# A change to a kernel

A Trainium2 kernel in raw Bass. Each change is traced through the code before it is run; then its result is given, and at the end why.

## The inputs

From the reference program:

~~~python
kernel_name = 'mk_gnn_resnorm_d1_gnn_r8_727a1e'
~~~

The reference program's inputs, by name, type and shape:

~~~text
x: float32 [12500, 128]
src: int32 [212500]
dst: int32 [212500]
edge_attr_16: float32 [212500, 16]
L0_gnn_ee_w1: float32 [16, 128]
L0_gnn_ee_b1: float32 [128]
L0_gnn_ee_g1: float32 [128]
L0_gnn_ee_bb1: float32 [128]
L0_gnn_ee_w2: float32 [128, 128]
L0_gnn_ee_b2: float32 [128]
L0_gnn_mlp_w1: float32 [128, 128]
L0_gnn_mlp_b1: float32 [128]
L0_gnn_mlp_g1: float32 [128]
L0_gnn_mlp_bb1: float32 [128]
L0_gnn_mlp_w2: float32 [128, 128]
L0_gnn_mlp_b2: float32 [128]
L0_gnn_mlp_g2: float32 [128]
L0_gnn_mlp_bb2: float32 [128]
~~~

## The kernel

This version passes the check below. Parts that the changes do not touch are left out, as marked.

~~~python
from contextlib import ExitStack
import numpy as np
import concourse.bass as bass
from concourse import mybir
F32, F32R, I32, BF16 = mybir.dt.float32, mybir.dt.float32r, mybir.dt.int32, mybir.dt.bfloat16
ALU = mybir.AluOpType
ACT = mybir.ActivationFunctionType
AX_X = mybir.AxisListType.X
P = 128
N, E, D, ED = 12500, 212500, 128, 16
EPS = 1e-5
GROUP_TILES = 8
GROUP_EDGES = GROUP_TILES * P
# ... lines 14 to 19 stand in the diff
SPLITS = 3
BLOCKS = 100
LIST = 20
LISTS = BLOCKS // LIST
LIST_COLS = LIST * NARROW
GATHER = (6, 5, 5, 5)
STREAMS = len(GATHER)
GATHER_AT = (0, 6, 11, 16, 21)
DENSE = 11
SETS = (DENSE + 1) // 2
MATCHES = ((0, 4), (4, 8), (8, DENSE))
PACKS_AT = (0, 4, 8, 11, 14, 17, LIST)
MIXED_TILES = GATHER_AT[-1] + DENSE
ROUNDS_ALL = -(-N // NARROW)
NT = -(-(N + WINDOW) // 32) * 32
NO_NODE = 1 << 20
PAIR = 2
PARTS = 4
BODY = 4
BODIES = GROUPS // BODY
# ... lines 40 to 48 left out
PER = 4
MIXED = TILES // MIXED_TILES
MIXED_BODIES = MIXED // 2
# ... lines 52 to 57 stand in the diff
BASES = DENSE_AT + MIXED * DENSE
RING = 3
GAP = 7712
STRIDE = NT + GAP
# ... lines 62 to 65 left out
def wait(engine, semaphore, value):
    if isinstance(value, int) and value <= 0:
        return
    engine.wait_ge(semaphore, value)
def build(nc, a):
    with ExitStack() as ctx:
        def sb(name, shape, dt=F32):
            return ctx.enter_context(nc.sbuf_tensor(name, shape, dt))
        def sem(name):
            return ctx.enter_context(nc.semaphore(name))
        table = sb("table", [P, 2, STRIDE])
        flat = table[:].rearrange("p k n -> p (k n)")
        taken = [NT, STRIDE + NT]
        def carve(k, cols, parts=P):
            taken[k] += cols
            assert taken[k] <= (k + 1) * STRIDE
            return flat[0:parts, taken[k] - cols:taken[k]]
# ... lines 83 to 87 left out
        column_sums = carve(0, 1)
        gram1 = carve(0, ED)
        gram = carve(0, P)
# ... lines 91 to 97 stand in the diff
        src_low = flat[:, NT:NT + DENSE * MIXED]
        assert NT + DENSE * MIXED <= SPLIT_AT
        h_split = flat[:, SPLIT_AT:SPLIT_AT + BLOCKS * SPLITS * D // 2].bitcast(BF16)
        rows = carve(1, 4 * GROUP_TILES * D).rearrange("p (s n) -> p s n", s=4)
# ... lines 102 to 107 stand in the diff
        near_rows = carve(1, GATHER_AT[-1] * D).rearrange("p (t d) -> p t d", d=D)
        low_match = carve(1, 2 * DENSE * P // 2).bitcast(BF16).rearrange("p (v t n) -> p v t n", v=2, t=DENSE)
        near_onehot = carve(1, 2 * GATHER[0] * NEAR).rearrange("p (s t w) -> p s t w", s=2, w=NEAR)
# ... lines 111 to 114 left out
        rel = sb("rel", [P, ALL_TILES])
# ... lines 116 to 120 left out
        ones_bf = sb("ones_bf", [P, P], BF16)
# ... lines 122 to 129 left out
        colvec = sb("colvec", [P, 7])
        mean_row = sb("mean_row", [1, ED])
        mean_col = sb("mean_col", [ED, 1])
# ... lines 133 to 146 stand in the diff
        counts = counts_even[:], counts_odd
        list_from = sb("list_from_sb", [P, LISTS])
        keys = sb("keys", [P, 2, LISTS, DENSE])
# ... lines 150 to 153 left out
        iota = summed[:, 0, 0:WINDOW]
        quarters = summed[:, 0, 0:D]
        key = summed[:].rearrange("p k n -> p (k n)")[:, D:D + DENSE * MIXED]
        ln = sb("ln", [P, 8 * PER * 3])
        center = sb("center_sb", [P, P])
        src_dense = spare[:, 2 * DENSE * MIXED:3 * DENSE * MIXED].bitcast(I32)
# ... lines 160 to 177 stand in the diff
        with nc.Block() as block:
            @block.sync
            def _(sp):
# ... lines 181 to 184 left out
                def reload(s, i):
                    sp.wait_ge(gram_done, i * GRAM_SLOTS + (s + 1 - GRAM_SLOTS))
# ... lines 187 to 189 left out
                sp.dma_start(table[0:MIXED, 1, 0:MIXED_EDGES].bitcast(I32), a["dst_mixed"]).then_inc(groups_in, 16)
                sp.dma_start(dst_i, a["dst_tiles"]).then_inc(dst_in, 16)
# ... lines 192 to 197 left out
            def _(act):
# ... lines 199 to 207 left out
                for k, n in enumerate(("ee_b2", "mlp_b1", "mlp_g1", "mlp_bb1", "mlp_b2", "mlp_g2", "mlp_bb2")):
                    act.dma_start(colvec[:, k:k + 1], a[n].rearrange("(d o) -> d o", o=1)).then_inc(weights_in, 16)
# ... lines 210 to 238 stand in the diff
                pool.memset(ones_bf[:], 1.0).then_inc(cleared, 1)
                pool.memset(table[:, 0, 0:NT], 0.0).then_inc(cleared, 1)
                pool.wait_ge(base_ready, 2)
                pool.memset(table[:, 1, 0:NT], 0.0).then_inc(cleared, 1)
            @block.tensor
            def _(pe):
                def gram_slot(n, s, i):
                    pe.wait_ge(gram_in[s], 16 * (i + 1))
                    for b in range(GRAM_BLOCKS):
                        mm = pe.matmul(ps[:, 0, 0:P + 1], gram_rows[:, s, b, 0:P], gram_rows[:, s, b, :],
                                       start=(n == 0 and b == 0), stop=True, skip_group_check=True)
                    mm.then_inc(gram_done, 1)
                pe.wait_ge(ones_set, 1)
                for s in range(GRAM_SLOTS):
                    gram_slot(s, s, 0)
                with pe.Fori(1, GRAM_BODIES) as i:
                    for s in range(GRAM_SLOTS):
# ... lines 256 to 263 stand in the diff
                pe.wait_ge(weights_in, 16 * WEIGHTS)
                pe.matmul(ps[0:1, 1, 0:ED], column_sums, fold[:], start=True, stop=True)
# ... lines 266 to 277 left out
                pe.matmul(ps[:, 0, 0:1], ee_shift[0:1, :], ones[0:1, 0:1], start=True, stop=True).then_inc(pe_step, 1)
            @block.vector
            def _(dve):
                steps = [0]
                def link(ins):
                    steps[0] += 1
                    ins.then_inc(step, 1)
# ... lines 285 to 316 stand in the diff
                dve.tensor_scalar(wide[:, 2:3], wide[:, 1:2], -1.0, 1.0, ALU.mult, ALU.add).then_inc(spread, 1)
# ... lines 318 to 336 stand in the diff
                link(dve.tensor_copy(column_sums, ps[:, 0, P:P + 1]))
                dve.wait_ge(pe_step, 1)
# ... lines 339 to 343 left out
                link(dve.tensor_tensor(cov[:], cov1[:], ps[0:ED, 5, 0:ED], ALU.subtract))
                dve.wait_ge(pe_step, 3)
                link(dve.tensor_tensor(prod[:, 0, :], ps[0:ED, 6, 0:D], ee_w1, ALU.mult))
                link(dve.tensor_scalar(prod[:, 1, :], ee_w1, mean_col[:, 0:1], None, ALU.mult))
                dve.wait_ge(pe_step, 4)
                dve.tensor_copy(ps[:, 5, 0:WINDOW], iota)
                dve.wait_ge(root_ready, 1)
                link(dve.reciprocal(bnrow[:, 0, :], bnrow[:, 2, :]))
                link(dve.tensor_tensor(bnrow[:, 1, :], bnrow[:, 0, :], rowvec[:, 1, :], ALU.mult))
                link(dve.tensor_tensor(bnrow[:, 2, :], ps[:, 7, D:2 * D], rowvec[:, 0, :], ALU.add))
                link(dve.tensor_tensor(bnrow[:, 3, :], rowvec[:, 0, :], bnrow[:, 2, :], ALU.subtract))
# ... lines 355 to 360 left out
                link(dve.tensor_scalar(ee_w1high, ee_w1f, low_rows[:, 1:2], None, ALU.mult))
                dve.tensor_tensor(ee_w1parts[:], ee_w1f, ee_w1high.bitcast(F32), ALU.subtract)
# ... lines 363 to 371 stand in the diff
            sem(n) for n in ("matched", "listed", "list_kept", "packed", "splits_summed", "folded", "dense_added", "keyed",
# ... lines 373 to 379 stand in the diff
        def open_round(windows):
            with nc.Block() as block:
                @block.gpsimd
                def _(pool):
                    for s in round_sems:
                        pool.sem_clear(s)
                @block.vector
                def _(dve):
                    at = 0
                    for first, last, views, width in windows:
                        dve.tensor_scalar(base_i[:, at:at + last - first], base[0:1, first:last], float(width), float(N),
                                          ALU.add, ALU.min)
                        for view in views:
                            dve.tensor_scalar(view, view, -float(width), None, ALU.add)
# ... lines 394 to 439 stand in the diff
                    def load(i, s):
                        for part in range(PARTS):
                            sp.dma_start(ea[part * PAIR * ED:(part + 1) * PAIR * ED, s, :],
                                         a["edges_t"][:, bass.ds((i * 2 + s) * 2 * GROUP_COLS, 2 * GROUP_COLS)]
                                         ).then_inc(ea_in[s], 16)
                    load(0, 0)
                    load(0, 1)
                    with sp.Fori(1, BODIES) as i:
                        for s in range(2):
                            sp.wait_ge(parts_done, i * BODY + (2 * s - 2))
                            load(i, s)
                @block.scalar
                def _(act):
                    def high(i, u):
                        if u % 2 == 0:
                            act.wait_ge(ea_in[u // 2], 16 * PARTS * (i + 1))
# ... lines 456 to 466 stand in the diff
                        wait(pool, features_done, i * BODY + (u - 1))
                        pool.wait_ge(high_done, i * BODY + u + 1)
# ... lines 469 to 484 stand in the diff
                        body(i)
                    body(BODIES - 1, last=True)
                @block.tensor
                def _(pe):
                    def features(g, u):
                        wait(pe, clamped, g - 1)
                        pe.wait_ge(parts_done, g + 1)
                        for pair in range(GROUP_TILES // PAIR):
                            mm = pe.matmul(ps[:, 2 * (u % 2) + pair // 2, (pair % 2) * PAIR * D:(pair % 2 + 1) * PAIR * D],
                                           ea_parts[:, u % 2, pair * P:(pair + 1) * P], ee_w1parts[:],
# ... lines 495 to 525 stand in the diff
        dense_rel = in_units[:, :, GATHER_AT[-1]:]
        x_in, h_out = ([sem(f"{n}{s}") for s in range(4)] for n in ("x_in", "h_out"))
        nodes_in, wide_iota_in, bits = sem("nodes_in"), sem("wide_iota_in"), sem("bits")
        projected, h_half, h_ready, h_kept, turned, h_copied = (
            sem(n) for n in ("projected", "h_half", "h_ready", "h_kept", "turned", "h_copied"))
        high_kept, rest_ready, mid_kept, low_kept = (
            sem(n) for n in ("high_kept", "rest_ready", "mid_kept", "low_kept"))
# ... lines 533 to 539 left out
        def over_chunks(engine, step_of, slots=2):
# ... lines 541 to 569 left out
        with nc.Block() as block:
            @block.sync
            def _(sp):
                def load(c, s, n):
                    wait(sp, h_ready, c - 3)
                    sp.dma_start(stage_x[:, s % 4, 0:n], a["x_t"][:, bass.ds(c * CHUNK, n)]).then_inc(x_in[s % 4], 16)
# ... lines 576 to 578 left out
                sp.dma_start(wide_iota, a["iota"]).then_inc(wide_iota_in, 16)
# ... lines 580 to 583 left out
            def _(pe):
                def project(c, s, n):
                    wait(pe, h_half, c - 3)
                    pe.matmul(ps[:, s % 4, 0:n], ee_w2[:], table[:, 0, bass.ds(c * CHUNK, n)], start=True, stop=True
                              ).then_inc(projected, 1)
                def turn_h(c, s, n):
                    pe.wait_ge(h_ready, c + 1)
                    pe.wait_ge(edge_made, 2)
                    wait(pe, high_kept, c - 3)
                    wait(pe, rest_ready, c - 3)
                    turn(pe, 4 + s % 4, staged_h[:, s % 4, :], CHUNK).then_inc(turned, 1)
                pe.matmul(ps[:, 7, 0:1], ee_w2[:], shift_col[:], start=True, stop=True).then_inc(edge_made, 1)
                lagging(pe, [project, between, turn_h], slots=8)
            @block.vector
            def _(dve):
                def combine(c, s, n):
                    dve.wait_ge(projected, c + 1)
                    wait(dve, turned, c - 3)
                    wait(dve, h_kept, c - 3)
# ... lines 603 to 612 left out
                def rest(c, s, n):
                    dve.wait_ge(high_kept, c + 1)
                    wait(dve, low_kept, c - 3)
                    dve.tensor_tensor(in_blocks(rests[s % 4]), in_blocks(ps[:, 4 + s % 4, :]), splits_of(c, 0),
# ... lines 617 to 626 stand in the diff
                dense_base = base[:, DENSE_AT:].rearrange("p (s t) -> p s t", t=DENSE)
                for j in range(STREAMS):
# ... lines 629 to 646 left out
            def _(act):
                def keep(c, s, n):
                    act.wait_ge(h_ready, c + 1)
                    act.copy(table[:, 0, bass.ds(c * CHUNK, n)], staged_h[:, s % 4, 0:n]).then_inc(h_kept, 1)
                def copy_rows(c, s, n):
                    act.wait_ge(turned, c + 1)
                    wait(act, h_out[s % 4], uses(c, s % 4, 4))
                    act.copy(staged_rows[:, s % 4, :], ps[:, 4 + s % 4, :]).then_inc(h_copied, 1)
                    act.copy(splits_of(c, 0), in_blocks(ps[:, 4 + s % 4, :])).then_inc(high_kept, 1)
                lagging(act, [keep, between, copy_rows], slots=8)
        LIST_BANKS, PACK_BANKS = (1, 2, 3), (5, 7)
# ... lines 658 to 664 left out
        with nc.Fori(0, rounds):
            open_round([(GROUPS, SPAN_AT, gathered_rel, NEAR),
                        (SPAN_AT, DENSE_AT, [dense_rel], NARROW)])
            with nc.Block() as block:
# ... lines 669 to 681 left out
                def _(pool):
# ... lines 683 to 690 left out
                    def body(i):
                        for v in range(2):
                            pool.wait_ge(idx_in[v], 16 * (i + 1))
                            for u in range(STREAMS):
                                gather((i * 2 + v) * STREAMS + u, u, v)
# ... lines 696 to 699 left out
                def _(pe):
                    def list_set(s, v, c, k):
# ... lines 702 to 704 left out
                        for t in set_of(k):
                            mm = pe.matmul(ps[:, LIST_BANKS[p % RING], (t % 2) * LIST_COLS:(t % 2 + 1) * LIST_COLS],
                                           low_match[:, v, t, :], match[:, t, :], start=True, stop=True)
                        mm.then_inc(listed, 1)
                    def pack(s, v, c, k):
# ... lines 710 to 714 left out
                        for b in range(PACKS_AT[k], PACKS_AT[k + 1]):
                            j = c * LIST + b
                            mm = pe.matmul(ps[:, PACK_BANKS[v], 0:SPLITS * D], counts[(v * LISTS + c) % 2][:, b, :],
# ... lines 718 to 721 left out
                    def sums(s, u):
# ... lines 723 to 726 left out
                        for t in range(GATHER[u]):
                            mm = pe.matmul(ps[:, 4 + 2 * (u % 2), 0:NEAR], near_rows[:, GATHER_AT[u] + t, :],
# ... lines 729 to 734 left out
                    def body(i, first=False, last=False):
                        for v in range(2):
                            s = i * 2 + v
                            late = 1 if last and v else 0
                            for c in range(LISTS):
                                for k in range(SETS):
                                    list_set(s, v, c, k)
                                    if c:
                                        pack(s, v, c - 1, k)
                                    elif not (first and v == 0):
                                        pack(s - 1, 1 - v, LISTS - 1, k)
                                if late <= c < STREAMS:
                                    sums(s, c - late)
                                if c == 1 and not (first and v == 0):
                                    fold(s - 1, 1 - v)
# ... lines 750 to 758 left out
                def _(act):
# ... lines 760 to 769 left out
                    def body(i):
                        for v in range(2):
                            for c in range(LISTS):
                                for k in range(SETS):
                                    keep_set(i * 2 + v, v, c, k)
# ... lines 775 to 807 left out
                    def add_window(s, u, denses):
                        g = s * STREAMS + u
                        at = dve.value_load(base_i[0:1, bass.ds(g, 1)], min_val=0, max_val=N)
                        dve.wait_ge(sums_done, g + 1)
                        wait(dve, added, g)
                        wait(dve, dense_added, denses)
                        here = table[:, 0, bass.ds(at, NEAR)]
                        dve.tensor_tensor(here, here, ps[:, 4 + 2 * (u % 2), 0:NEAR], ALU.add).then_inc(added, 1)
# ... lines 816 to 852 left out
                    def body(i, first=False, last=False):
                        for v in range(2):
                            unit(i * 2 + v, v, first and v == 0, last and v == 1)
# ... lines 856 to 897 left out
        made, stats, ready, bn_root = ([sem(f"{n}{k}") for k in range(2)]
# ... lines 899 to 965 left out
        with nc.Block() as block:
# ... lines 967 to 989 left out
            def _(pe):
                def center_rows(c, s, n):
                    pe.wait_ge(residual, c + 1)
                    wait(pe, normed, c - (BANKS - 1))
                    for k in range(PER):
                        mm = pe.matmul(ps[0:n // PER, s, k * D:(k + 1) * D], summed[:, s % 2, k:n:PER], center[:],
# ... lines 996 to 1020 left out
            def _(act):
                def relu(c, s, n):
                    wait(act, residual, c - 3)
                    act.activation(staged_relu[:, s % 4, 0:n], y2[:, bass.ds(c * CHUNK, n)], ACT.Relu,
                                   bias=bn_col[:, 1, 3:4], scale=bn_col[:, 1, 1:2]).then_inc(relu2, 1)
                def square(c, s, n):
                    q = n // PER
                    act.wait_ge(centered, c + 1)
                    wait(act, measured, c - 3)
# ... lines 1030 to 1036 left out
def kernel(x, src, dst, edge_attr_16, L0_gnn_ee_w1, L0_gnn_ee_b1, L0_gnn_ee_g1, L0_gnn_ee_bb1, L0_gnn_ee_w2,
# ... lines 1038 to 1041 left out
    def laid(v):
        return np.ascontiguousarray(v)
    padded = TILES * P
    x, src, dst, edges = (np.asarray(v) for v in (x, src, dst, edge_attr_16))
    src_p = np.zeros(padded, src.dtype)
    src_p[:E] = src
    dst_p = np.full(padded, NO_NODE, dst.dtype)
# ... lines 1049 to 1055 stand in the diff
    w1bd = np.zeros((PARTS, PAIR, ED, PAIR, D), w1.dtype)
    for q in range(PAIR):
        w1bd[:, q, :, q] = w1
# ... lines 1059 to 1061 left out
    eye = np.eye(P, dtype=np.float32)
    arrays = {
        "x": laid(x), "x_t": laid(x.T),
# ... lines 1065 to 1071 stand in the diff
                        .reshape(PAIR * ED, TILES // PAIR * P)),
        "ee_w1bd": laid(w1bd.reshape(P, PAIR * D)), "low_rows": laid(low.reshape(P, 2)),
        "ee_w1": laid(w1), "ee_w2": laid(L0_gnn_ee_w2),
# ... lines 1075 to 1079 left out
        "ident": eye, "center": laid(eye - np.float32(1.0 / D)), "iota": laid(np.tile(np.arange(LIST_COLS, dtype=np.float32), (P, 1))),
        "block_mask": laid(np.kron(np.eye(P // ED, dtype=np.float32), np.ones((ED, ED), np.float32))),
        "fold": laid(np.tile(np.eye(ED, dtype=np.float32), (P // ED, 1))),
# ... lines 1083 to 1090 left out
~~~

## The check

Each version is built for the chip and then run in the instruction-level simulator with its race detector on. The run must end, and the outputs must be finite and agree with the reference within bounds. A version can fail by a data race, a semaphore race, a deadlock, NaN or inf, wrong values, a read of memory that it has not written, or a refusal by the build. The simulator fills memory that was never written with NaN and refuses most reads of bytes that still belong to an earlier tile.

## Change 1, to the kernel above

~~~diff
--- before.py
+++ after.py
@@ -14,6 +14,8 @@
 GROUPS = -(-E // GROUP_EDGES)
 TILES = GROUPS * GROUP_TILES
 WINDOW = 96
+SLIM = 16
+QUARTERS = 4
 NEAR = 64
 NARROW = 11
 SPAN = 104
@@ -52,6 +54,8 @@
 NEAR_GROUPS = STREAMS * MIXED
 MIXED_EDGES = MIXED_TILES * P
 ROW_GROUPS = MIXED_TILES // GROUP_TILES
+GROUP_SETS = GROUP_TILES // QUARTERS
+ROW_ENDS = MIXED_TILES + ROW_GROUPS + STREAMS + 1
 ALL_TILES = TILES
 SPAN_AT = GROUPS + NEAR_GROUPS
 DENSE_AT = SPAN_AT + MIXED
@@ -91,7 +95,9 @@
         rowvec = carve(0, 3 * D).rearrange("p (k d) -> p k d", k=3)
         bnrow = carve(0, 5 * D).rearrange("p (k d) -> p k d", k=5)
         block_mask = carve(0, P)
-        dst_i = carve(0, ALL_TILES).bitcast(I32)
+        tile_base = carve(0, ALL_TILES)
+        dst_i = tile_base.bitcast(I32)
+        group_place = carve(0, GROUPS * GROUP_SETS)
         ones = carve(0, P)
         ee_shift = carve(0, D)
         ee_w1 = carve(0, D, ED)
@@ -102,6 +108,12 @@
         onehot = carve(1, 2 * GROUP_TILES * WINDOW).rearrange("p (s t w) -> p s t w", s=2, w=WINDOW)
         stage_x = carve(1, 4 * CHUNK).rearrange("p (s n) -> p s n", s=4)
         spare = stage_x.rearrange("p s n -> p (s n)")
+        taken[1] = STRIDE + NT
+        edge_rows = carve(1, 2 * GROUP_TILES * (D + 1)).rearrange("p (s t w) -> p s t w", s=2, w=D + 1)
+        slim_onehot = carve(1, 2 * GROUP_TILES * SLIM).rearrange("p (s t w) -> p s t w", s=2, w=SLIM)
+        tile_sums = carve(1, 2 * GROUP_SETS * D).rearrange("p (s k d) -> p s k d", s=2, d=D)
+        tile_counts = carve(1, 2 * GROUP_SETS * P // 2).bitcast(BF16).rearrange("p (s k d) -> p s k d", s=2, d=P)
+        group_placing = carve(1, 2 * GROUP_SETS * WINDOW).rearrange("p (s k w) -> p s k w", s=2, w=WINDOW)
         taken[1] = STRIDE + NT
         gram_rows = carve(1, GRAM_SLOTS * GRAM_BLOCKS * (P + 1)).rearrange("p (s b w) -> p s b w", s=GRAM_SLOTS, w=P + 1)
         taken[1] = STRIDE + NT
@@ -133,14 +145,13 @@
         cov = sb("cov", [ED, ED])
         cov1 = sb("cov1", [ED, ED])
         prod = sb("prod", [ED, 2, D])
-        least = sb("least", [MIXED, ROW_GROUPS])
-        most = sb("most", [MIXED, ROW_GROUPS])
-        least_mixed = sb("least_mixed", [MIXED, STREAMS + DENSE + 1])
-        most_mixed = sb("most_mixed", [MIXED, STREAMS + DENSE + 1])
+        least = sb("least", [MIXED, ROW_ENDS])
+        most = sb("most", [MIXED, ROW_ENDS])
+        turned_ends = sb("turned_ends", [MIXED, QUARTERS, MIXED_TILES // QUARTERS])
         base = sb("base", [P, BASES])
         base_i = sb("base_i", [1, max(GROUPS, DENSE_AT - GROUPS)], I32)
         place = sb("place", [P, MIXED])
-        place_col = sb("place_col_sb", [P, 1])
+        place_col = sb("place_col_sb", [P, 2])
         wide = sb("wide", [P, 4])
         rounds_i = sb("rounds_i", [1, 1], I32)
         counts_even = sb("counts_even", [P, LIST, P], BF16)
@@ -160,18 +171,19 @@
         ln_squares, ln_root, ln_rstd = (ln[:, m * 8 * PER:(m + 1) * 8 * PER].rearrange("p (s k) -> p s k", s=8) for m in range(3))
         bits_of = [spare[:, k * DENSE * MIXED:(k + 1) * DENSE * MIXED].bitcast(I32) for k in range(2)]
         counts_flat = counts_even[:].rearrange("p b w -> p (b w)")
-        halves = counts_flat[:, 0:2 * (GROUP_TILES // 2) * WINDOW].rearrange("p (s t w) -> p s t w", s=2, w=WINDOW)
         rests = [summed[:, 0, :], summed[:, 1, :], counts_flat[:, 0:2 * CHUNK].bitcast(F32),
                  counts_flat[:, 2 * CHUNK:4 * CHUNK].bitcast(F32)]
         ps = ctx.enter_context(nc.psum_tensor("ps", [P, 8, 512], F32))
         base_dram = nc.dram_tensor("base_scratch", (BASES,), F32, kind="Internal").ap()
+        tiles_dram = nc.dram_tensor("tiles_scratch", (MIXED * MIXED_TILES,), F32, kind="Internal").ap()
+        quarters_dram = nc.dram_tensor("quarters_scratch", (QUARTERS, GROUPS * GROUP_SETS), F32, kind="Internal").ap()
         turned_dram = nc.dram_tensor("base_turned", (DENSE, MIXED), F32, kind="Internal").ap()
         h_dram = nc.dram_tensor("h_scratch", (N, D), F32, kind="Internal").ap()
         weights_in, dst_in, groups_in, base_out, base_in = (
             sem(n) for n in ("weights_in", "dst_in", "groups_in", "base_out", "base_in"))
         gram_in = [sem(f"gram_in{s}") for s in range(GRAM_SLOTS)]
-        gram_done, ones_set, wide_ready, edge_made, ends, place_in = (
-            sem(n) for n in ("gram_done", "ones_set", "wide_ready", "edge_made", "ends", "place_in"))
+        gram_done, ones_set, wide_ready, edge_made, ends, place_in, tile_in = (
+            sem(n) for n in ("gram_done", "ones_set", "wide_ready", "edge_made", "ends", "place_in", "tile_in"))
         base_ready, step, pe_step, cleared = sem("base_ready"), sem("step"), sem("pe_step"), sem("cleared")
         root_ready, spread = sem("root_ready"), sem("spread")
         WEIGHTS = 16 + 7
@@ -210,29 +222,43 @@
                 act.wait_ge(cleared, 1)
                 act.activation(act_warm[:], eps[:], ACT.Sqrt)
                 act.wait_ge(base_ready, 1)
-                act.dma_start(base_dram[0:GROUPS].rearrange("(r j) -> r j", j=ROW_GROUPS), least[:]).then_inc(base_out, 16)
-                act.dma_start(base_dram[GROUPS:SPAN_AT].rearrange("(r j) -> r j", j=STREAMS), least_mixed[:, 0:STREAMS]
+                at = MIXED_TILES
+                act.dma_start(base_dram[0:GROUPS].rearrange("(r j) -> r j", j=ROW_GROUPS), least[:, at:at + ROW_GROUPS]
                               ).then_inc(base_out, 16)
-                act.dma_start(base_dram[SPAN_AT:DENSE_AT].rearrange("(r o) -> r o", o=1), least_mixed[:, STREAMS + DENSE:]
+                at += ROW_GROUPS
+                act.dma_start(base_dram[GROUPS:SPAN_AT].rearrange("(r j) -> r j", j=STREAMS), least[:, at:at + STREAMS]
+                              ).then_inc(base_out, 16)
+                at += STREAMS
+                act.dma_start(base_dram[SPAN_AT:DENSE_AT].rearrange("(r o) -> r o", o=1), least[:, at:at + 1]
                               ).then_inc(base_out, 16)
                 act.dma_start(base_dram[DENSE_AT:BASES].rearrange("(r t) -> r t", t=DENSE),
-                              least_mixed[:, STREAMS:STREAMS + DENSE]).then_inc(base_out, 16)
+                              least[:, GATHER_AT[-1]:MIXED_TILES]).then_inc(base_out, 16)
+                act.dma_start(tiles_dram.rearrange("(r t) -> r t", t=MIXED_TILES), least[:, 0:MIXED_TILES]
+                              ).then_inc(base_out, 16)
+                act.dma_start(quarters_dram.rearrange("q (r i) -> r q i", r=MIXED), turned_ends[:]).then_inc(base_out, 16)
                 for t in range(DENSE):
                     act.dma_start(turned_dram[t, :].rearrange("(r o) -> r o", o=1),
-                                  least_mixed[:, STREAMS + t:STREAMS + t + 1]).then_inc(base_out, 16)
-                act.wait_ge(base_out, 16 * (4 + DENSE))
+                                  least[:, GATHER_AT[-1] + t:GATHER_AT[-1] + t + 1]).then_inc(base_out, 16)
+                act.wait_ge(base_out, 16 * (6 + DENSE))
                 act.dma_start(base[:], base_dram.rearrange("(o g) -> o g", o=1).broadcast_to([P, BASES])
                               ).then_inc(base_in, 16)
-                act.wait_ge(ones_set, 2)
+                act.wait_ge(ones_set, 3)
+                for q in range(QUARTERS):
+                    act.dma_start(group_place[32 * q:32 * q + SLIM, :],
+                                  quarters_dram[q:q + 1, :].broadcast_to([SLIM, GROUPS * GROUP_SETS])).then_inc(place_in, 16)
                 for t in range(DENSE):
                     act.dma_start(place[t * NARROW:(t + 1) * NARROW, :],
                                   turned_dram[t:t + 1, :].broadcast_to([NARROW, MIXED])).then_inc(place_in, 16)
+                act.wait_ge(spread, 1)
+                act.dma_start(tile_base, tiles_dram.rearrange("(o t) -> o t", o=1).broadcast_to([P, ALL_TILES])
+                              ).then_inc(tile_in, 16)
                 act.wait_ge(pe_step, 4)
                 act.activation(bnrow[:, 2, :], ps[:, 7, 0:D], ACT.Sqrt, bias=eps[:]).then_inc(root_ready, 1)
             @block.gpsimd
             def _(pool):
                 pool.memset(gram_rows[:, :, :, P:], 1.0).then_inc(ones_set, 1)
                 pool.memset(place[:], 0.0).then_inc(ones_set, 1)
+                pool.memset(group_place, 0.0).then_inc(ones_set, 1)
                 pool.memset(eps[:], EPS).then_inc(cleared, 1)
                 pool.memset(ones, 1.0).then_inc(cleared, 1)
                 pool.memset(wide[:], 0.0).then_inc(cleared, 1)
@@ -256,8 +282,7 @@
                         gram_slot(None, s, i)
                 pe.wait_ge(cleared, 2)
                 pe.wait_ge(spread, 3)
-                pe.matmul(ps[:, 6, 0:1], ones, wide[:, 0:1], start=True, stop=False)
-                pe.matmul(ps[:, 6, 0:1], ones, wide[:, 3:4], start=False, stop=True).then_inc(wide_ready, 1)
+                pe.matmul(ps[:, 6, 0:1], ones, wide[:, 0:1], start=True, stop=True).then_inc(wide_ready, 1)
                 for s in range(GRAM_REST):
                     gram_slot(None, s, GRAM_BODIES)
                 pe.wait_ge(step, 2)
@@ -285,32 +310,35 @@
                     dve.wait_ge(step, steps[0])
                 dve.wait_ge(groups_in, 16)
                 mixed = table[0:MIXED, 1, 0:MIXED_EDGES].bitcast(I32)
-                for k, (op, near, far) in enumerate(((ALU.min, least, least_mixed), (ALU.max, most, most_mixed))):
-                    dve.tensor_reduce(near[:], mixed.rearrange("r (j e) -> r j e", j=ROW_GROUPS), AX_X, op)
-                    for j in range(STREAMS):
-                        dve.tensor_reduce(far[:, j:j + 1], mixed[:, GATHER_AT[j] * P:GATHER_AT[j + 1] * P], AX_X, op)
-                    dve.tensor_reduce(far[:, STREAMS:STREAMS + DENSE],
-                                      mixed[:, GATHER_AT[-1] * P:].rearrange("r (t e) -> r t e", t=DENSE), AX_X, op
+                for k, (op, far) in enumerate(((ALU.min, least), (ALU.max, most))):
+                    dve.tensor_reduce(far[:, 0:MIXED_TILES], mixed.rearrange("r (t e) -> r t e", e=P), AX_X, op
                                       ).then_inc(ends, 1)
                     dve.wait_ge(ends, k + 1)
-                    dve.tensor_reduce(far[:, STREAMS + DENSE:], far[:, STREAMS:STREAMS + DENSE], AX_X, op
+                    at = MIXED_TILES
+                    dve.tensor_reduce(far[:, at:at + ROW_GROUPS],
+                                      far[:, 0:MIXED_TILES].rearrange("r (j t) -> r j t", j=ROW_GROUPS), AX_X, op)
+                    at += ROW_GROUPS
+                    for j in range(STREAMS):
+                        dve.tensor_reduce(far[:, at + j:at + j + 1], far[:, GATHER_AT[j]:GATHER_AT[j + 1]], AX_X, op)
+                    at += STREAMS
+                    if k == 0:
+                        dve.tensor_copy(turned_ends[:], far[:, 0:MIXED_TILES].rearrange("r (i q) -> r q i", q=QUARTERS))
+                    dve.tensor_reduce(far[:, at:at + 1], far[:, GATHER_AT[-1]:MIXED_TILES], AX_X, op
                                       ).then_inc(base_ready, 1)
                 dve.wait_ge(dst_in, 16)
                 dve.wait_ge(base_ready, 2)
                 dve.tensor_tensor(most[:], most[:], least[:], ALU.subtract)
-                dve.tensor_tensor(most_mixed[:], most_mixed[:], least_mixed[:], ALU.subtract)
                 dve.tensor_copy(rel[:], dst_i).then_inc(spread, 1)
                 dve.wait_ge(spread, 1)
-                dve.tensor_scalar(most[:], most[:], float(WINDOW), None, ALU.is_ge)
-                dve.tensor_scalar(most_mixed[:, 0:STREAMS], most_mixed[:, 0:STREAMS], float(NEAR), None, ALU.is_ge)
-                dve.tensor_scalar(most_mixed[:, STREAMS + DENSE:], most_mixed[:, STREAMS + DENSE:], float(SPAN), None,
-                                  ALU.is_ge)
-                dve.tensor_scalar(most_mixed[:, STREAMS:STREAMS + DENSE], most_mixed[:, STREAMS:STREAMS + DENSE],
-                                  float(NARROW), None, ALU.is_ge).then_inc(spread, 1)
+                at = 0
+                for last, width in ((GATHER_AT[-1], SLIM), (MIXED_TILES, NARROW), (MIXED_TILES + ROW_GROUPS, WINDOW),
+                                    (ROW_ENDS - 1, NEAR), (ROW_ENDS, SPAN)):
+                    ins = dve.tensor_scalar(most[:, at:last], most[:, at:last], float(width), None, ALU.is_ge)
+                    at = last
+                ins.then_inc(spread, 1)
                 dve.wait_ge(cleared, 3)
                 dve.wait_ge(spread, 2)
-                dve.tensor_reduce(wide[0:MIXED, 0:1], most[:], AX_X, ALU.max)
-                dve.tensor_reduce(wide[0:MIXED, 3:4], most_mixed[:], AX_X, ALU.max).then_inc(spread, 1)
+                dve.tensor_reduce(wide[0:MIXED, 0:1], most[:], AX_X, ALU.max).then_inc(spread, 1)
                 dve.wait_ge(wide_ready, 1)
                 dve.tensor_scalar(wide[:, 1:2], ps[:, 6, 0:1], 0.5, None, ALU.is_ge).then_inc(spread, 1)
                 dve.wait_ge(spread, 4)
@@ -318,19 +346,23 @@
                 dve.tensor_scalar(rounds_i[:], wide[0:1, 1:2], float(ROUNDS_ALL - 1), 1.0, ALU.mult, ALU.add)
                 dve.wait_ge(base_in, 16)
                 dve.wait_ge(spread, 5)
-                dve.wait_ge(place_in, 16 * DENSE)
+                dve.wait_ge(place_in, 16 * (DENSE + QUARTERS))
                 dve.wait_ge(weights_in, 16 * WEIGHTS)
+                by_group = group_place.rearrange("p (g k) -> p g k", k=GROUP_SETS)
+                dve.tensor_tensor(by_group, by_group, base[:, 0:GROUPS].unsqueeze(2).broadcast_to([P, GROUPS, GROUP_SETS]),
+                                  ALU.subtract)
                 dve.tensor_tensor(place[:], place[:], base[:, SPAN_AT:DENSE_AT], ALU.subtract).then_inc(spread, 1)
                 dve.wait_ge(spread, 6)
+                dve.tensor_scalar(group_place, group_place, wide[:, 2:3], place_col[:, 1:2], ALU.mult, ALU.add)
                 dve.tensor_scalar(place[:], place[:], wide[:, 2:3], place_col[:, 0:1], ALU.mult, ALU.add)
-                for first, last, width in ((SPAN_AT, BASES, NARROW), (GROUPS, SPAN_AT, NEAR), (0, GROUPS, WINDOW)):
-                    ins = dve.tensor_scalar(base[:, first:last], base[:, first:last], wide[:, 2:3], float(width),
-                                            ALU.mult, ALU.subtract)
-                ins.then_inc(spread, 1)
+                for first, last, width in ((SPAN_AT, BASES, NARROW), (GROUPS, SPAN_AT, NEAR), (0, GROUPS, SLIM)):
+                    dve.tensor_scalar(base[:, first:last], base[:, first:last], wide[:, 2:3], float(width),
+                                      ALU.mult, ALU.subtract)
+                dve.wait_ge(tile_in, 16)
+                dve.tensor_scalar(tile_base, tile_base, wide[:, 2:3], float(SLIM), ALU.mult, ALU.subtract
+                                  ).then_inc(spread, 1)
                 dve.wait_ge(spread, 7)
-                in_groups = rel[:, 0:TILES].rearrange("p (g t) -> p g t", t=GROUP_TILES)
-                dve.tensor_tensor(in_groups, in_groups,
-                                  base[:, 0:GROUPS].unsqueeze(2).broadcast_to([P, GROUPS, GROUP_TILES]), ALU.subtract)
+                dve.tensor_tensor(rel[:], rel[:], tile_base, ALU.subtract)
                 dve.wait_ge(gram_done, GRAM_LOADS)
                 dve.wait_ge(weights_in, 16 * WEIGHTS)
                 link(dve.tensor_tensor(gram, ps[:, 0, 0:P], block_mask, ALU.mult))
@@ -363,9 +395,9 @@
                 dve.wait_ge(pe_step, 5)
                 link(dve.tensor_copy(shift_col[:], ps[:, 0, 0:1]))
         ea_in = [sem("ea_in0"), sem("ea_in1")]
-        high_done, parts_done, features_done, clamped, onehot_done, sums_done, added, halved = (
+        high_done, parts_done, features_done, clamped, onehot_done, sums_done, added, sums_kept, placed = (
             sem(n) for n in ("high_done", "parts_done", "features_done", "clamped", "onehot_done", "sums_done", "added",
-                             "halved"))
+                             "sums_kept", "placed"))
         idx_in = [sem("idx_in0"), sem("idx_in1")]
         src_in = sem("src_in")
         matched, listed, list_kept, packed, splits_summed, folded, dense_added, keyed, prepared, padded_counts = (
@@ -373,7 +405,7 @@
                              "prepared", "padded_counts"))
         gathering = sem("gathering")
         gathered = [sem(f"gathered{s}") for s in range(4)]
-        round_sems = [*ea_in, high_done, parts_done, features_done, clamped, onehot_done, sums_done, added, halved,
+        round_sems = [*ea_in, high_done, parts_done, features_done, clamped, onehot_done, sums_done, added, sums_kept, placed,
                       matched, listed, list_kept, packed, splits_summed, folded, dense_added, keyed, prepared,
                       padded_counts,
                       src_in, *idx_in, gathering, *gathered]
@@ -394,46 +426,53 @@
                         at += last - first
         def move_base(dve, first, last, width):
             dve.tensor_scalar(base[:, first:last], base[:, first:last], float(width), None, ALU.add)
+        def sums_bank(u):
+            return ps[:, 4 + 2 * (u % 2), 0:GROUP_SETS * (D + 1)].rearrange("p (k w) -> p k w", w=D + 1)
+        def folded_at(u):
+            return ps[:, 4 + 2 * (u % 2), 320:320 + 2 * WINDOW].rearrange("p (k w) -> p k w", k=2)
         def window_sums(dve):
-            nodes = ps[:, 5, 0:WINDOW]
+            nodes = ps[:, 5, 0:SLIM]
             def make_onehot(g, u):
                 wait(dve, sums_done, g - 1)
-                dve.tensor_tensor(onehot[:, u % 2],
-                                  nodes.unsqueeze(1).broadcast_to([P, GROUP_TILES, WINDOW]),
+                dve.tensor_tensor(slim_onehot[:, u % 2],
+                                  nodes.unsqueeze(1).broadcast_to([P, GROUP_TILES, SLIM]),
                                   rel[:, bass.ds(g * GROUP_TILES, GROUP_TILES)].unsqueeze(2)
-                                  .broadcast_to([P, GROUP_TILES, WINDOW]), ALU.is_equal).then_inc(onehot_done, 1)
+                                  .broadcast_to([P, GROUP_TILES, SLIM]), ALU.is_equal).then_inc(onehot_done, 1)
             def clamp(g, u):
                 dve.wait_ge(features_done, g + 1)
                 wait(dve, sums_done, g - 1)
                 b = 2 * (u % 2)
-                dve.tensor_tensor(rows[:, u % 2, :].rearrange("p (t d) -> p t d", d=D),
+                dve.tensor_tensor(edge_rows[:, u % 2, :, 0:D],
                                   ps[:, b:b + 2, :].rearrange("p b (t d) -> p (b t) d", d=D),
                                   ee_negshift[:].unsqueeze(1).broadcast_to([P, GROUP_TILES, D]), ALU.max
                                   ).then_inc(clamped, 1)
             def add_window(g, u):
                 at = dve.value_load(base_i[0:1, bass.ds(g, 1)], min_val=0, max_val=NT - WINDOW)
-                dve.wait_ge(sums_done, g + 1)
+                dve.wait_ge(folded, g + 1)
                 wait(dve, added, g)
                 here = table[:, 0:2, bass.ds(at, WINDOW)]
-                made = ps[:, 4 + 2 * (u % 2), 0:2 * WINDOW].rearrange("p (k w) -> p k w", k=2)
-                dve.tensor_tensor(here, here, made, ALU.add
-                                  ).then_inc(added, 1)
-            def body(i, last=False):
+                dve.tensor_tensor(here, here, folded_at(u), ALU.add).then_inc(added, 1)
+            def body(i, first=False, last=False):
                 for u in range(BODY):
                     if not (last and u == BODY - 1):
                         make_onehot(i * BODY + u + 1, u + 1)
                         clamp(i * BODY + u + 1, u + 1)
-                    add_window(i * BODY + u, u)
+                    if not (first and u == 0):
+                        add_window(i * BODY + u - 1, u - 1)
+            dve.memset(edge_rows[:, :, :, D:], 1.0)
+            for u in range(2):
+                dve.memset(sums_bank(u), 0.0)
             make_onehot(0, 0)
             clamp(0, 0)
-            body(0)
+            body(0, first=True)
             with dve.Fori(1, BODIES - 1) as i:
                 body(i)
             body(BODIES - 1, last=True)
+            add_window(GROUPS - 1, BODY - 1)
         nc.all_engine_barrier()
         rounds = nc.values_load(rounds_i[0:1, 0:1], min_val=1, max_val=ROUNDS_ALL)
         with nc.Fori(0, rounds):
-            open_round([(0, GROUPS, [rel[:, 0:TILES]], WINDOW)])
+            open_round([(0, GROUPS, [rel[:, 0:TILES]], SLIM)])
             with nc.Block() as block:
                 @block.sync
                 def _(sp):
@@ -456,11 +495,24 @@
                         wait(act, parts_done, i * BODY + (u - 1))
                         act.activation(ea_high[:, u % 2, :], ea[:, u // 2, (u % 2) * GROUP_COLS:(u % 2 + 1) * GROUP_COLS],
                                        ACT.Copy, scale=low_rows[:, 0:1]).then_inc(high_done, 1)
-                    for u in range(BODY):
-                        high(0, u)
-                    with act.Fori(1, BODIES) as i:
+                    def keep_sums(g, u):
+                        act.wait_ge(sums_done, g + 1)
+                        wait(act, folded, g - 1)
+                        act.copy(tile_counts[:, u % 2], sums_bank(u)[:, :, D:].broadcast_to([P, GROUP_SETS, P]))
+                        act.copy(tile_sums[:, u % 2], sums_bank(u)[:, :, 0:D]).then_inc(sums_kept, 1)
+                    def body(i, last=False):
                         for u in range(BODY):
-                            high(i, u)
+                            if u < 2:
+                                high(i, u + 2)
+                            elif not last:
+                                high(i + 1, u - 2)
+                            keep_sums(i * BODY + u, u)
+                    high(0, 0)
+                    high(0, 1)
+                    body(0)
+                    with act.Fori(1, BODIES - 1) as i:
+                        body(i)
+                    body(BODIES - 1, last=True)
                 @block.gpsimd
                 def _(pool):
                     def split(i, u):
@@ -469,16 +521,19 @@
                         pool.tensor_tensor(ea_parts[:, u % 2, :],
                                            ea[:, u // 2, (u % 2) * GROUP_COLS:(u % 2 + 1) * GROUP_COLS],
                                            ea_high[:, u % 2, :].bitcast(F32), ALU.subtract).then_inc(parts_done, 1)
-                    def halve(i, u):
-                        pool.wait_ge(onehot_done, i * BODY + u + 1)
-                        wait(pool, sums_done, i * BODY + (u - 1))
-                        pool.tensor_tensor(halves[:, u % 2], onehot[:, u % 2, 0:GROUP_TILES // 2],
-                                           onehot[:, u % 2, GROUP_TILES // 2:], ALU.add).then_inc(halved, 1)
+                    def place_groups(i, u):
+                        g = i * BODY + u
+                        wait(pool, folded, g - 1)
+                        pool.tensor_tensor(group_placing[:, u % 2],
+                                           iota.unsqueeze(1).broadcast_to([P, GROUP_SETS, WINDOW]),
+                                           group_place[:, bass.ds(g * GROUP_SETS, GROUP_SETS)].unsqueeze(2)
+                                           .broadcast_to([P, GROUP_SETS, WINDOW]), ALU.is_equal).then_inc(placed, 1)
                     def body(i, last=False):
                         for u in range(BODY):
                             if not (last and u == BODY - 1):
                                 split(i if u < BODY - 1 else i + 1, (u + 1) % BODY)
-                            halve(i, u)
+                            place_groups(i, u)
+                    pool.tensor_scalar(tile_base, tile_base, float(SLIM), None, ALU.add)
                     split(0, 0)
                     body(0)
                     with pool.Fori(1, BODIES - 1) as i:
@@ -495,31 +550,43 @@
                                            start=True, stop=True)
                         mm.then_inc(features_done, 1)
                     def sums(g, u):
-                        wait(pe, added, g - 1)
+                        wait(pe, sums_kept, g - 1)
                         pe.wait_ge(onehot_done, g + 1)
-                        pe.wait_ge(halved, g + 1)
-                        for t in range(GROUP_TILES // 2):
-                            pe.matmul(ps[:, 4 + 2 * (u % 2), WINDOW:2 * WINDOW], ones_bf[:], halves[:, u % 2, t, :],
-                                      start=(t == 0), stop=(t == GROUP_TILES // 2 - 1))
                         pe.wait_ge(clamped, g + 1)
                         for t in range(GROUP_TILES):
-                            mm = pe.matmul(ps[:, 4 + 2 * (u % 2), 0:WINDOW], rows[:, u % 2, t * D:(t + 1) * D],
-                                           onehot[:, u % 2, t, :], start=(t == 0), stop=(t == GROUP_TILES - 1))
+                            q = t % QUARTERS
+                            mm = pe.matmul(sums_bank(u)[32 * q:32 * q + SLIM, t // QUARTERS, :], slim_onehot[:, u % 2, t, :],
+                                           edge_rows[:, u % 2, t, :], start=True, stop=True, tile_position=(0, 32 * q))
                         mm.then_inc(sums_done, 1)
-                    def body(i, last=False):
+                    def fold_tiles(g, u):
+                        wait(pe, added, g - 1)
+                        pe.wait_ge(sums_kept, g + 1)
+                        pe.wait_ge(placed, g + 1)
+                        for k in range(GROUP_SETS):
+                            pe.matmul(folded_at(u)[:, 1, :], tile_counts[:, u % 2, k, :],
+                                      group_placing[:, u % 2, k, :].bitcast(BF16)[:, 1:2 * WINDOW:2],
+                                      start=(k == 0), stop=(k == GROUP_SETS - 1))
+                        for k in range(GROUP_SETS):
+                            mm = pe.matmul(folded_at(u)[:, 0, :], tile_sums[:, u % 2, k, :], group_placing[:, u % 2, k, :],
+                                           start=(k == 0), stop=(k == GROUP_SETS - 1))
+                        mm.then_inc(folded, 1)
+                    def body(i, first=False, last=False):
                         for u in range(BODY):
                             g = i * BODY + u
                             if not (last and u == BODY - 1):
                                 features(g + 1, u + 1)
                             sums(g, u)
+                            if not (first and u == 0):
+                                fold_tiles(g - 1, u - 1)
                     features(0, 0)
-                    body(0)
+                    body(0, first=True)
                     with pe.Fori(1, BODIES - 1) as i:
                         body(i)
                     body(BODIES - 1, last=True)
+                    fold_tiles(GROUPS - 1, BODY - 1)
                 @block.vector
                 def _(dve):
-                    move_base(dve, 0, GROUPS, WINDOW)
+                    move_base(dve, 0, GROUPS, SLIM)
                     window_sums(dve)
         in_units = rel[:, 0:MIXED * MIXED_TILES].rearrange("p (s t) -> p s t", t=MIXED_TILES)
         gathered_rel = [in_units[:, :, GATHER_AT[j]:GATHER_AT[j + 1]] for j in range(STREAMS)]
@@ -617,10 +684,7 @@
                                       ALU.subtract).then_inc(rest_ready, 1)
                 dve.wait_ge(edge_made, 1)
                 dve.tensor_tensor(per_edge[:], ps[:, 7, 0:1], colvec[:, 0:1], ALU.add).then_inc(edge_made, 1)
-                in_groups = rel[:, 0:TILES].rearrange("p (g t) -> p g t", t=GROUP_TILES)
-                dve.tensor_tensor(in_groups, in_groups,
-                                  base[:, 0:GROUPS].unsqueeze(2).broadcast_to([P, GROUPS, GROUP_TILES]), ALU.add
-                                  ).then_inc(bits, 1)
+                dve.tensor_tensor(rel[:], rel[:], tile_base, ALU.add).then_inc(bits, 1)
                 dve.wait_ge(bits, 1)
                 dve.wait_ge(edge_made, 2)
                 near_base = base[:, GROUPS:SPAN_AT].rearrange("p (s j) -> p s j", j=STREAMS)
@@ -1049,7 +1113,9 @@
     dst_p[:E] = dst
     dst_near = np.pad(dst, (0, padded - E), mode="edge")
     src_units = src_p.reshape(MIXED, MIXED_TILES, P)
-    place_col = np.where(np.arange(P) < DENSE * NARROW, np.arange(P) % NARROW, -N).astype(np.float32)
+    rows_of_place = np.arange(P)
+    place_col = np.stack([np.where(rows_of_place < DENSE * NARROW, rows_of_place % NARROW, -N),
+                          np.where(rows_of_place % 32 < SLIM, rows_of_place % 32, -N)], axis=1).astype(np.float32)
     edges_p = np.zeros((padded, ED), edges.dtype)
     edges_p[:E] = edges
     w1 = np.asarray(L0_gnn_ee_w1)
@@ -1065,7 +1131,7 @@
         "src_tiles": laid(src_units[:, :GATHER_AT[-1]].reshape(-1, P).T),
         "src_dense": laid(src_units[:, GATHER_AT[-1]:].reshape(-1, P).T),
         "dst_tiles": laid(dst_p.reshape(TILES, P).T),
-        "dst_mixed": laid(dst_near.reshape(MIXED, MIXED_EDGES)), "place_col": laid(place_col.reshape(P, 1)),
+        "dst_mixed": laid(dst_near.reshape(MIXED, MIXED_EDGES)), "place_col": laid(place_col),
         "list_from": laid(np.tile(np.arange(LISTS, dtype=np.float32) * LIST_COLS, (P, 1))),
         "edges": laid(edges_p.reshape(P, TILES * ED)),
         "edges_t": laid(edges_p.reshape(TILES // PAIR, PAIR, P, ED).transpose(1, 3, 0, 2)
~~~

### Trace

**Step 1. The diff, hunk by hunk.**
- Constants: SLIM 16, QUARTERS 4, GROUP_SETS 2, ROW_ENDS.
- Carve 0: `dst_i` becomes `tile_base` plus an alias; `group_place` is new.
- Carve 1: `edge_rows`, `slim_onehot`, `tile_sums`, `tile_counts` and `group_placing` overlay `rows`.
- `least` and `most` widen to ROW_ENDS; `turned_ends`, a two-column `place_col`, two DRAM scratches and `tile_in` are added.
- ACT prologue: more stores, a reload into `group_place` and `tile_base`, `ones_set` 3.
- PE prologue: one matmul for `wide`. DVE prologue: reductions, `spread` 1 to 7, `rel` minus `tile_base`.
- Window phase: `sums_bank` and `folded_at` in banks 4 and 6, DVE reordered; `sums_kept`, `placed` and `folded` replace `halved`. ACT gains `keep_sums`, Pool gains `place_groups`, PE gains `fold_tiles`.
- Projection: `rel` plus `tile_base`. Host: `place_col`.

**Step 2. Sizes.** GROUPS = 208, TILES = 1664, MIXED_TILES = 32, MIXED = 52, BODIES = 52. ROW_ENDS = 32+4+4+1 = 41. New carve 1 columns: 2064+256+512+256+384 = 3472, under GAP 7712; `rows`+`onehot` already reached 5632. `group_place` adds 416 columns to carve 0, whose total includes left-out lines and cannot be formed here.

**Step 3. Prologue layout.** Do the `at` offsets agree? The reductions write 0:32, 32:36, 36:40, 40:41; the thresholds end at 21, 32, 36, 40, 41 with SLIM, NARROW, WINDOW, NEAR, SPAN. They agree. `turned_ends` holds `far[r, i*4+q]`, stored at column r*8+i = g*2+k, matching `t % QUARTERS` and `t // QUARTERS` in `sums`.

**Step 4. Prologue ordering.** Is `tile_base` loaded while `dst_i` is still read? ACT waits `spread` 1, which the `rel` copy from `dst_i` raises. Stores leave after `base_ready` 1, which follows the `turned_ends` copy in DVE order; readbacks follow `base_out` 16*(6+11), and there are 6+11 stores. `group_place` loads follow `ones_set` 3, the Pool memset. `place_in` receives 4+11 DMAs and DVE waits 16*15. `spread` counts: rel 1, thresholds 2, reduce 3, wide 4 and 5, place 6, tile_base 7. All match.

**Step 5. Arithmetic over rounds.** Not wide: `tile_base` = tile start − 16, `rel` = dst − start + 16, and `open_round` takes off 16. Pool adds 16 to `tile_base` each round, so `rel + tile_base` is dst again in the projection. Wide: base −16, moving by 16, and `group_place` becomes row % 32, so the tile lands at 0..15 of the window. Unused rows hold about −N and match nothing.

**Step 6. Does `h_split` overwrite `tile_base` before its new read?** SPLIT_AT lies at least 572 columns past NT, and the 19200-column `h_split` must end below the reused carve 1 space, so it likely covers `tile_base`. The printed DVE lines do the `rel` add, then `dve.wait_ge(bits, 1)`. The ACT copy into `splits_of(c, 0)` follows `turned`, which follows `h_ready`. Where DVE calls `combine` is left out, but its definition precedes the add and the calls appear to come later. No fault is shown.

**Step 7. Operands.** Slim matmul: lhsT [128,16], rhs [128,129], output at partitions 32q, `tile_position=(0, 32 * q)`; the column tile matches the start partition. 258 columns and 320:512 both fit one bank. Pool operands (`iota`, `group_place`, `group_placing`) are SBUF. Counts up to 128 are exact in bf16, and the high half of fp32 0 or 1 is bf16 0 or 1. Partitions 16..31 of each quadrant, read by ACT, are zeroed by `dve.memset(sums_bank(u), 0.0)`, which precedes `clamp(0)`, awaited by `sums(0)`.

**Step 8. First trips for progress.** PE: features 0, features 1, sums 0, features 2, sums 1, fold 0, features 3, sums 2, fold 1. ACT: high 0, 1, 2, keep 0, high 3, keep 1. Pool: split 0, split 1, place 0, split 2, place 1. DVE: onehot and clamp 0, then 1, then 2, add 0. Fold 0 needs `sums_kept` 1 and `placed` 1, both reachable; add 0 needs `folded` 1. The last trip adds fold 207 and add 207 outside the body. No cycle appears.

**Step 9. Which accesses share a PSUM bank?** `sums_bank(u)` is columns 0:258 and `folded_at(u)` is columns 320:512 of the same bank, 4 or 6, over all partitions. For even g the bank is 4. Is `sums(g)`, which writes bank 4, ordered after `add_window(g-2)`, which reads bank 4?

The removed line is `wait(pe, added, g - 1)` in `sums`: `added` ≥ g−1 meant add_window(g−2) was done. It now stands only in `fold_tiles`. The new `sums` waits are `sums_kept` ≥ g−1, `onehot_done` ≥ g+1 and `clamped` ≥ g+1.

Take g = 2. `sums_kept` ≥ 1 means ACT copied group 0, which precedes fold 0 and says nothing of add 0. `clamped` ≥ 3 is raised by clamp(2). In the DVE body at u = 1 the order is make_onehot(2), clamp(2), add_window(0): the add comes after the clamp. PE may therefore start sums(2) when clamp(2) ends, while DVE next issues the add 0 read of `folded_at(0)`.

**Step 10. Can another path order them?** fold 0 precedes sums 2 on PE, but add 0 only waits for fold 0. features(3) waits `clamped` ≥ 2, older still. fold_tiles(0) waits `added` ≥ −1, nothing; fold_tiles(1), which waits `added` ≥ 0, comes after sums 2. No semaphore links add 0 to sums 2. A middle trip, g = 100, is the same: sums(100) is gated by clamp(100), and add_window(98) follows that clamp.

The columns are disjoint, so no byte is spoiled by address. The Trainium skill's PSUM page says two engines in one bank and quadrant at once raise a collision, even at disjoint columns, and asks for guards by bank and quadrant. sums(g) writes all four quadrants; the add reads all 128 partitions. Clamp(g) releases both, so overlap is likely.

**Step 11. Other pairs in that bank.** `keep_sums(g)` on ACT can also overlap add_window(g−2) on DVE: it waits `folded` ≥ g−1 and `sums_done`, never `added`. That is a second unordered pair in the bank. fold(g) against keep(g) is closed by `sums_kept` g+1.

**Step 12. Weighing.** Values, counts and progress hold on the printed lines. The one fault is the lost order between `sums(g)` and `add_window(g-2)` in banks 4 and 6, met from group 2. The forecast is a PSUM bank conflict; the doubt is whether the detector treats disjoint columns of a bank as a conflict.

Verdict before the run: it fails with a data race (chance of passing: 27 in 100).

### Result

The version was refused by the build.

~~~text
AssertionError: tensor_tensor on nc.gpsimd: is_equal with in0 dt.float32, in1 dt.float32 and out dt.float32 has no Pool-engine datapath: with a floating-point out the Pool engine runs only pow, or add, subtract and mult on floating-point inputs (neuron-cc: NCC_IBIR766 "the Pool engine only supports pow/add/subtract/mult for float TensorTensor", or NCC_IXCG966 / NCC_IXCG083 when in0 is a 32- or 64-bit integer); use nc.vector.tensor_tensor
  line 516, in build: @block.gpsimd
  line 538, in _: body(0)
  line 535, in body: place_groups(i, u)
  line 527, in place_groups: pool.tensor_tensor(group_placing[:, u % 2],
~~~

## Trying a fix

The build refuses `pool.tensor_tensor(group_placing[:, u % 2], ...)` in `place_groups`: `ALU.is_equal` on float32 inputs with a float32 output has no Pool datapath. Change 1 added this comparison in place of `halve`, whose operation was an add. Step 7 checked only that the Pool operands lie in SBUF. The other printed Pool operations of the window phase are a subtract in `split` and an add on `tile_base`. The comparison needs an engine that has it: DVE already runs the same form in `make_onehot`, and the message names it. Placing group g at the head of trip g raises `placed` before `fold_tiles(g)` needs it. More DVE work also widens the unordered gap of Steps 9 and 11, so `sums` gets its `added` wait back, which covers both pairs.

~~~diff
--- before.py
+++ after.py
@@ -453,6 +453,13 @@
                 here = table[:, 0:2, bass.ds(at, WINDOW)]
                 dve.tensor_tensor(here, here, folded_at(u), ALU.add).then_inc(added, 1)
+            def place_groups(g, u):
+                wait(dve, folded, g - 1)
+                dve.tensor_tensor(group_placing[:, u % 2],
+                                  iota.unsqueeze(1).broadcast_to([P, GROUP_SETS, WINDOW]),
+                                  group_place[:, bass.ds(g * GROUP_SETS, GROUP_SETS)].unsqueeze(2)
+                                  .broadcast_to([P, GROUP_SETS, WINDOW]), ALU.is_equal).then_inc(placed, 1)
             def body(i, first=False, last=False):
                 for u in range(BODY):
+                    place_groups(i * BODY + u, u)
                     if not (last and u == BODY - 1):
                         make_onehot(i * BODY + u + 1, u + 1)
@@ -522,16 +529,8 @@
                                            ea[:, u // 2, (u % 2) * GROUP_COLS:(u % 2 + 1) * GROUP_COLS],
                                            ea_high[:, u % 2, :].bitcast(F32), ALU.subtract).then_inc(parts_done, 1)
-                    def place_groups(i, u):
-                        g = i * BODY + u
-                        wait(pool, folded, g - 1)
-                        pool.tensor_tensor(group_placing[:, u % 2],
-                                           iota.unsqueeze(1).broadcast_to([P, GROUP_SETS, WINDOW]),
-                                           group_place[:, bass.ds(g * GROUP_SETS, GROUP_SETS)].unsqueeze(2)
-                                           .broadcast_to([P, GROUP_SETS, WINDOW]), ALU.is_equal).then_inc(placed, 1)
                     def body(i, last=False):
                         for u in range(BODY):
                             if not (last and u == BODY - 1):
                                 split(i if u < BODY - 1 else i + 1, (u + 1) % BODY)
-                            place_groups(i, u)
                     pool.tensor_scalar(tile_base, tile_base, float(SLIM), None, ALU.add)
                     split(0, 0)
@@ -551,4 +550,5 @@
                         mm.then_inc(features_done, 1)
                     def sums(g, u):
+                        wait(pe, added, g - 1)
                         wait(pe, sums_kept, g - 1)
                         pe.wait_ge(onehot_done, g + 1)
~~~

DVE has the comparison, and `placed` still rises once per group, 208 in all. At trip g the wait asks for fold g-2, which add g-2 has already awaited in trip g-1, so no cycle forms. The wait of `sums(g)` on add g-2 needs fold g-2 and, since clamp(g) stands before that add on DVE, features(g) and sums g-2, all issued earlier on PE. What remains is whatever the refusal hid: the tiled matmuls, the broadcast ACT copy into bf16, and left-out lines that reuse changed space. Passing is somewhat likelier than not. Chance of passing: 60 in 100.

The patched version passed the check.

The run confirms that `is_equal` builds on DVE and that the patched version passes; it was not run on a chip. The patch cures the fault and gives up Pool's share of the work and any overlap of `sums(g)` with add g-2. The `added` wait was not tested alone. "widens the unordered gap" is false: `place_groups` precedes `clamp`, outside the gap before `add_window`. Issuing the add before `clamp` is another order.

## Why change 1 failed

The build's own message gives the rule that decides the case: which operations a Pool `tensor_tensor` may run depends on its data types, and a comparison with a floating-point output is outside them. Before the change `halve` was an add and the comparison of `make_onehot` was on `dve`, so neither broke the rule.

On a chip. The build refuses this version, so no program exists and nothing reaches a chip.

The trace in hindsight. Step 7 went wrong. It closed the new Pool instruction with "Pool operands (`iota`, `group_place`, `group_placing`) are SBUF", a test of memory only. Whether Pool can run the operation on those types was not asked, though the diff showed an add replaced by a comparison.

Steps 9 to 11 named a second fault, and their order holds against the code: in a DVE trip `clamp(g)` precedes `add_window(g-2)`, and `sums(g)` no longer waits on `added`. The build stopped first, and the patched version restores that wait, so no run shows whether the detector would report the pairs. Step 12 was false in calling it "The one fault", and the forecast of a data race missed the refusal.

To carry over. When a change puts a new `tensor_tensor` on the Pool engine, check the ALU operation against the input and output types as well as the memory: with a float output only pow, or add, subtract and mult on float inputs, are accepted, so a float `is_equal` there is refused.
